# A change to a kernel

A Trainium2 kernel in Tile for eight cores. Each change is traced through the code before it is run; then its result is given, and at the end why.

## The reference

~~~python
import numpy as np
import jax
import jax.numpy as jnp
def _softmax(x, axis=-1):
    return jax.nn.softmax(x, axis=axis)
def _gelu(x):
    return jax.nn.gelu(x, approximate=True)
def _silu(x):
    return jax.nn.silu(x)
def _sigmoid(x):
    return jax.nn.sigmoid(x)
def _layernorm(x, axis=-1, eps=1e-05):
    m = jnp.mean(x, axis=axis, keepdims=True)
    v = jnp.var(x, axis=axis, keepdims=True)
    return (x - m) / jnp.sqrt(v + eps)
def _scatter_add(tgt, idx, src, axis=0):
    return tgt.at[idx].add(src)
def _segment_sum(src, seg, n):
    return jax.ops.segment_sum(src, seg, n)
kernel_name = 'mk_cond_resid_d1_seqx_r4_d7d879'
def setup_float32(seed: int=0):
    np.random.seed(seed)
    _w = jnp.asarray
    def _rec_inputs():
        import jax
        import jax.numpy as jnp
        _rk = jax.random.key(0)
        x = -0.0005207 + 1.001 * jax.random.normal(jax.random.fold_in(_rk, 1), (16, 256, 256), jnp.float32)
        _lenS = 256 - jax.random.randint(jax.random.fold_in(_rk, 7), (16,), 0, max(1, 256 // 4) + 1, jnp.int32)
        _lenS2 = 256 - jax.random.randint(jax.random.fold_in(_rk, 8), (16,), 0, max(1, 256 // 4) + 1, jnp.int32)
        fside_Bx8_0 = jax.random.uniform(jax.random.fold_in(_rk, 11), (16, 8), jnp.float32, 0.0, 0.556406)
        condB_sharedgateprob = jax.random.uniform(jax.random.fold_in(_rk, 12), (16,), jnp.float32, 0.0, 0.794948)
        return (x, fside_Bx8_0, condB_sharedgateprob)
    x, fside_Bx8_0, condB_sharedgateprob = _rec_inputs()
    def _L0_cond_setup():
        import jax, jax.numpy as jnp
        import numpy as np
        E, B, S, D, F = (8, 2, 256, 256, 1024)
        key = jax.random.key(0)
        ks = jax.random.split(key, 9)
        sc_d = 1.0 / np.sqrt(D)
        sc_f = 1.0 / np.sqrt(F)
        hidden_states = jax.random.normal(ks[0], (B, S, D), dtype=jnp.float32)
        gating_probs = jax.nn.softmax(jax.random.normal(ks[1], (B, E), dtype=jnp.float32), axis=-1)
        shared_gate_prob = jax.nn.sigmoid(jax.random.normal(ks[2], (B, 1), dtype=jnp.float32))
        Wg = jax.random.normal(ks[3], (E, D, F), dtype=jnp.float32) * sc_d
        Wu = jax.random.normal(ks[4], (E, D, F), dtype=jnp.float32) * sc_d
        Wd = jax.random.normal(ks[5], (E, F, D), dtype=jnp.float32) * sc_f
        Sg = jax.random.normal(ks[6], (D, F), dtype=jnp.float32) * sc_d
        Su = jax.random.normal(ks[7], (D, F), dtype=jnp.float32) * sc_d
        Sd = jax.random.normal(ks[8], (F, D), dtype=jnp.float32) * sc_f
        return {'hidden_states': hidden_states, 'gating_probs': gating_probs, 'shared_gate_prob': shared_gate_prob, 'Wg': Wg, 'Wu': Wu, 'Wd': Wd, 'Sg': Sg, 'Su': Su, 'Sd': Sd}
    _L0_cond_all = _L0_cond_setup()
    _L0_cond_in = {k: v for k, v in _L0_cond_all.items() if k in ('Wg', 'Wu', 'Wd', 'Sg', 'Su', 'Sd')}
    del _L0_cond_all
    return {'x': x, 'fside_Bx8_0': fside_Bx8_0, 'condB_sharedgateprob': condB_sharedgateprob, 'L0_cond_Wg': _L0_cond_in['Wg'], 'L0_cond_Wu': _L0_cond_in['Wu'], 'L0_cond_Wd': _L0_cond_in['Wd'], 'L0_cond_Sg': _L0_cond_in['Sg'], 'L0_cond_Su': _L0_cond_in['Su'], 'L0_cond_Sd': _L0_cond_in['Sd']}
def reference_float32(x, fside_Bx8_0, condB_sharedgateprob, L0_cond_Wg, L0_cond_Wu, L0_cond_Wd, L0_cond_Sg, L0_cond_Su, L0_cond_Sd):
    import jax
    import jax.numpy as jnp
    def _L0_cond_ref(hidden_states, gating_probs, shared_gate_prob, Wg, Wu, Wd, Sg, Su, Sd):
        import jax, jax.numpy as jnp
        import numpy as np
        E, B, S, D, F = (8, 2, 256, 256, 1024)
        h = hidden_states
        g = jnp.einsum('bsd,edf->ebsf', h, Wg)
        u = jnp.einsum('bsd,edf->ebsf', h, Wu)
        expert_outs = jnp.einsum('ebsf,efd->ebsd', jax.nn.silu(g) * u, Wd)
        expert_output = jnp.einsum('be,ebsd->bsd', gating_probs, expert_outs)
        shared = jnp.einsum('bsf,fd->bsd', jax.nn.silu(h @ Sg) * (h @ Su), Sd)
        sg = shared_gate_prob[:, :, None]
        return (1.0 - sg) * expert_output + sg * shared
    x = x + _L0_cond_ref(x, fside_Bx8_0, condB_sharedgateprob[:, None], L0_cond_Wg, L0_cond_Wu, L0_cond_Wd, L0_cond_Sg, L0_cond_Su, L0_cond_Sd)
    return x
_drawn_inputs = setup_float32
def setup_float32(seed=0):
    import zlib
    import numpy as np
    out = dict(_drawn_inputs(seed))
    spreads = {}
    factors = {}
    for name, (base, spread) in spreads.items():
        noise = np.random.default_rng([zlib.crc32(name.encode()), seed]).standard_normal(out[name].shape)
        drawn = base * np.exp(spread * noise) if base else spread * noise
        out[name] = jnp.asarray(drawn.astype(out[name].dtype))
    for name, factor in factors.items():
        out[name] = (out[name] * factor).astype(out[name].dtype)
    return out
def setup_inputs():
    return {k: jnp.asarray(v).astype(jnp.bfloat16) for k, v in setup_float32(0).items()}
def reference(**inputs):
    out = reference_float32(**{k: v.astype(jnp.float32) for k, v in inputs.items()})
    return jax.tree.map(lambda v: v.astype(jnp.bfloat16), out)
~~~

## The kernel

This version passes the check below.

~~~python
from contextlib import ExitStack
from concourse import mybir, masks
from concourse.libnrt import PhysicalAddress, logical_to_physical_core_id
from concourse.kernels.custom_comms.operand import get_peer_info
BF = mybir.dt.bfloat16
F32 = mybir.dt.float32
ACT = mybir.ActivationFunctionType
ALU = mybir.AluOpType
ENG = mybir.EngineType
E, F, D = 9, 1024, 256
GROUPS = [list(range(8))]
QUARTERS = [slice(d, d + 64) for d in (0, 128, 64, 192)]
LAG = (5, 6)
TOKENS = (256, 192, 64)
TAIL = 24
LEAD = 1
def input_shard_spec():
    s = ("core_a", "core_b", "hbm")
    return {"x": (s, None, None), "fside_Bx8_0": (s, None), "condB_sharedgateprob": (s,)}
def gather_to_rank0(tc, cc, pieces, waits):
    for arm in tc.SwitchCoreId([ENG.Pool, ENG.SP]):
        node = arm.pa.node_id
        base = arm.logical - arm.logical % 8
        r = arm.logical - base
        pa0 = PhysicalAddress.from_phys(logical_to_physical_core_id(base, node), node_id=node)
        if r:
            peer = get_peer_info(arm.pa, pa0)
            for sem, _, parts, _ in pieces:
                for src, dst in parts:
                    cc.remote_dma(dst(r), src, remote_sem=sem, local_sem=sem, pid=pa0.pnc,
                                  routing_id=pa0.rid, dma_engine_mask=peer.peer_dma_mask)
            for sem, _, parts, _ in pieces:
                cc.wait_inc(sem, bin(peer.peer_dma_mask).count("1") * len(parts),
                            acquire_for_writing=[src for src, _ in parts], block_collective=True)
        else:
            total = 0
            for k in range(1, 8):
                pk = PhysicalAddress.from_phys(logical_to_physical_core_id(base + k, node), node_id=node)
                total += bin(get_peer_info(pk, pa0).peer_dma_mask).count("1")
            for k, piece in enumerate(pieces):
                piece[3](True)
                if k == 0:
                    cc.wait_entry_barrier(synchronizes=[p[1] for p in pieces])
                for sem, sent in waits:
                    if sent[-1] is piece:
                        cc.wait_inc(sem, total * sum(len(p[2]) for p in sent), acquire=[p[1] for p in sent])
                        for p in sent:
                            p[3](False)
def kernel(tc, ins, outs):
    nc = tc.nc
    out = outs[0].rearrange("b s d -> (b s) d").rearrange("(r n) d -> n r d", r=8)
    xrows = ins["x"].rearrange("b s d -> (b s) d")
    x = ins["x"].rearrange("b s d -> (b s) d").rearrange("(q p) d -> p q d", p=128)
    Wg, Wu, Wd = ins["L0_cond_Wg"], ins["L0_cond_Wu"], ins["L0_cond_Wd"]
    Sg, Su, Sd = ins["L0_cond_Sg"], ins["L0_cond_Su"], ins["L0_cond_Sd"]
    with ExitStack() as ctx:
        const = ctx.enter_context(tc.sbuf_pool(name="const", bufs=1))
        work = ctx.enter_context(tc.sbuf_pool(name="work", bufs=5))
        pairs = ctx.enter_context(tc.sbuf_pool(name="pairs", bufs=3))
        keep = ctx.enter_context(tc.sbuf_pool(name="keep", bufs=1))
        pg = ctx.enter_context(tc.psum_pool(name="pg", bufs=3))
        pu = ctx.enter_context(tc.psum_pool(name="pu", bufs=3))
        pacc = ctx.enter_context(tc.psum_pool(name="pacc", bufs=2))
        xs = const.tile([128, 2, D], BF, name="xs")
        wg = [const.tile([128, 2, F], BF, name=f"wg{e}") for e in range(E)]
        wu = [const.tile([128, 2, F], BF, name=f"wu{e}") for e in range(E)]
        wd = [const.tile([128, 8, D], BF, name=f"wd{e}") for e in range(E)]
        gsrc = [(Wg[e] if e < 8 else Sg).rearrange("(c p) f -> p c f", p=128) for e in range(E)]
        usrc = [(Wu[e] if e < 8 else Su).rearrange("(c p) f -> p c f", p=128) for e in range(E)]
        dsrc = [(Wd[e] if e < 8 else Sd).rearrange("(c p) f -> p c f", p=128) for e in range(E)]
        gp = const.tile([128, 2, 8], BF, name="gp")
        sg = const.tile([128, 2], BF, name="sg")
        ident = const.tile([128, 128], BF, name="ident")
        warm = const.tile([128, 128], BF, name="warm")
        xq0 = const.tile([128, D], BF, name="xq0")
        xq1 = const.tile([128, 128], BF, name="xq1")
        every = [const.tile([128, 7, 2, D], BF, name=f"every{p}") for p in range(2)]
        every_q = [const.tile([32, 7, D], BF, name=f"every_q{i}") for i in range(2)]
        arrivals = (*every_q[::-1], *every[::-1])
        def load_gu(e, lo, hi):
            f = slice(lo * 128, hi * 128)
            nc.sync.dma_start(out=wg[e][:, :, f], in_=gsrc[e][:, :, f])
            nc.sync.dma_start(out=wu[e][:, :, f], in_=usrc[e][:, :, f])
        def load_d(e, lo, hi):
            nc.sync.dma_start(out=wd[e][:, lo:hi], in_=dsrc[e][:, lo:hi])
        xT = const.tile([128, 2, 2, 128], BF, name="xT")
        xT2 = const.tile([128, 2, 256], BF, name="xT2")
        with tc.manual_schedule(engines={ENG.SP, ENG.Pool, ENG.Activation}):
            nc.gpsimd.dma_start(out=gp[:].rearrange("p b e -> p (b e)"),
                                in_=ins["fside_Bx8_0"].rearrange("b e -> (b e)").partition_broadcast(128))
            nc.gpsimd.dma_start(out=sg[:], in_=ins["condB_sharedgateprob"][:].partition_broadcast(128))
            masks.make_identity(nc, ident[:])
            nc.sync.dma_start(out=xs[:, 0], in_=x[:, 0])
            load_gu(0, 0, 2)
            nc.sync.dma_start_transpose(out=xT[:, 1], in_=xrows[128:256])
            nc.vector.memset(warm[:], 0.0)
            nc.vector.memset(xq0[96:128], 0.0)
            nc.scalar.activation(out=wg[0][:, 0, 256:257], in_=warm[:, 0:1], func=ACT.Silu)
            nc.scalar.dma_start(out=wg[0][:, :, 256:512], in_=gsrc[0][:, :, 256:512])
            nc.scalar.dma_start(out=wu[0][:, :, 256:512], in_=usrc[0][:, :, 256:512])
            load_gu(0, 4, 6)
            load_gu(0, 6, 8)
            load_gu(1, 0, 2)
            load_d(0, 0, 4)
            load_gu(1, 2, 4)
            load_gu(1, 4, 6)
            load_d(0, 4, 8)
            load_gu(1, 6, 8)
            for e in range(2, 4):
                for c in range(0, 8, 4):
                    load_gu(e, c, c + 4)
                    load_d(e - 1, c, c + 4)
            for e in range(4, E + 1):
                for c in range(0, 8, 4 if e == 8 else 8):
                    if e < E:
                        load_gu(e, c, c + (4 if e == 8 else 8))
                for c in range(0, 8, 4):
                    load_d(e - 1, c, c + 4)
                if e == 6:
                    for q in range(2):
                        nc.sync.dma_start_transpose(out=xT2[:, :, q * 128:q * 128 + 128],
                                                    in_=xrows[256 + q * 128:384 + q * 128])
                    for q in range(1, 2):
                        nc.sync.dma_start(out=xs[:, q], in_=x[:, q])
                    nc.sync.dma_start(out=xq0[64:96], in_=xrows[448:480])
                    for dh in range(2):
                        nc.sync.dma_start(out=xq1[64 + dh * 32:96 + dh * 32],
                                          in_=xrows[480:512, dh * 128:(dh + 1) * 128])
        coef = const.tile([128, 2, E], F32, name="coef")
        om = const.tile([128, 2], F32, name="om")
        hsum, wsum, hpair = {}, {}, {}
        h2 = keep.tile([128, 8 * E, TOKENS[2]], BF, name="h2")
        sm = const.tile([128, 7, 128], F32, name="sm")
        r = [const.tile([128, 128], F32, name=f"r{i}") for i in range(4)]
        def sum_weights(w, v, eng):
            eng.tensor_add(out=w[:, :, 0:2], in0=v[:, :, :, 0:128], in1=v[:, :, :, 128:256])
            eng.tensor_sub(out=w[:, :, 2:4].rearrange("p i a d -> p i (a d)"), in0=v[:, :, 0], in1=v[:, :, 1])
            eng.tensor_add(out=w[:, :, 4], in0=v[:, :, 0, 0:128], in1=v[:, :, 1, 128:256])
        def sum_weights_half(n):
            w = pairs.tile([128, 2, 5, 128], BF, name="wsum", bufs=5)
            e, c = divmod(n % 18 * 4, 8)
            sum_weights(w, wd[e][:, c:c + 4].rearrange("p (i j) d -> p i j d", j=2),
                        nc.gpsimd if n in (19, 21, 27, 29, 31, 33, 35) else nc.vector)
            wsum[n] = w
        def sum_hidden_half(n):
            t = pairs.tile([128, 2, 5, 128], BF, name="hsum", bufs=5)
            h, m = hpair[n], TOKENS[n // 18] // 2
            nc.vector.tensor_add(out=t[:, :, 0:2, 0:m], in0=h[:, :, 0].rearrange("p i (a d) -> p i a d", a=2),
                                 in1=h[:, :, 1].rearrange("p i (a d) -> p i a d", a=2))
            nc.vector.tensor_sub(out=t[:, :, 2:4, 0:m], in0=h[:, :, :, m:2 * m], in1=h[:, :, :, 0:m])
            nc.vector.tensor_add(out=t[:, :, 4, 0:m], in0=h[:, :, 0, 0:m], in1=h[:, :, 1, m:2 * m])
            hsum[n] = t
        def down_products(p, k):
            n, i = divmod(p * 36 + k, 2)
            e, c = divmod(k * 2, 8)
            m = TOKENS[p] // 2
            h, t, w = hpair[n][:, i], hsum[n][:, i, :, 0:m], wsum[n][:, i]
            ha, hb = h[:, 0, 0:m], h[:, 1, m:2 * m]
            ba, bb = wd[e][:, c, 0:128], wd[e][:, c + 1, 128:256]
            if k == 0:
                m_acc[p] = [pacc.tile([128, 4, 128], F32, name=f"m{p}{i}", tag="acc") for i in range(2)]
            for m1, (a, b) in enumerate(((t[:, 4], w[:, 4]), (hb, w[:, 2]), (t[:, 0], bb), (t[:, 3], w[:, 1]),
                                         (t[:, 1], ba), (ha, w[:, 3]), (t[:, 2], w[:, 0]))):
                dst = m_acc[p][m1 // 4][:, m1 % 4]
                if p:
                    dst, a, b = dst[:, 0:m], b, a
                nc.tensor.matmul(dst, a, b, start=k == 0 and m1 % 4 == 0, stop=k == 35, skip_group_check=True)
        m_acc = {}
        def take_products(p):
            m = 128 if p == 0 else TOKENS[p] // 2
            for i in range(2):
                n = 4 - i
                nc.scalar.copy(out=sm[:, 4 * i:4 * i + n, 0:m], in_=m_acc[p][i][:, 0:n, 0:m])
        def combine_products(p, xb, yb):
            m = 128 if p == 0 else TOKENS[p] // 2
            m1, n4, m5, n7, m2, m3, m6 = [sm[:, i, 0:m] for i in range(7)]
            c11, c12, c21, c22 = [t[:, 0:m] for t in r]
            v = nc.vector
            w = nc.gpsimd if p else v
            yield lambda: v.tensor_sub(out=c11, in0=m1, in1=n4)
            yield lambda: w.tensor_add(out=c12, in0=m3, in1=m5)
            yield lambda: w.tensor_sub(out=c21, in0=m2, in1=n4)
            yield lambda: w.tensor_sub(out=c22, in0=m1, in1=m2)
            yield lambda: v.tensor_sub(out=c11, in0=c11, in1=m5)
            yield lambda: w.tensor_add(out=c22, in0=c22, in1=m3)
            yield lambda: w.tensor_add(out=yb(1, 0), in0=c21, in1=xb(1, 0))
            yield lambda: w.tensor_add(out=yb(0, 1), in0=c12, in1=xb(0, 1))
            yield lambda: v.tensor_sub(out=c11, in0=c11, in1=n7)
            yield lambda: w.tensor_add(out=c22, in0=c22, in1=m6)
            yield lambda: v.tensor_add(out=yb(0, 0), in0=c11, in1=xb(0, 0))
            yield lambda: w.tensor_add(out=yb(1, 1), in0=c22, in1=xb(1, 1))
        items = [(p, e, c0) for p in range(2) for e in range(E) for c0 in range(0, 8, 2)]
        items += [(2, e, c0) for e in range(E) for c0 in range(0, 8, 4)]
        b = [(2, e, c0) for e in range(E) for c0 in range(0, 8, 2)]
        state = {}
        def project(dst, w, it, q=None):
            p, e, c0 = it
            xt = (lambda k: xT[:, :, k], lambda k: xT2[:, k, 0:192], lambda k: xT2[:, k, 192:256])[p]
            if it == (0, 0, 0):
                for k in range(2):
                    for j in range(2):
                        nc.tensor.matmul(dst[:, j, q * 128:(q + 1) * 128], w[:, k, j * 128:(j + 1) * 128],
                                         xT[:, q, k], start=j + k + q == 0, stop=k == 1, skip_group_check=True)
                return
            for j in range(dst.shape[1]):
                for k in range(2):
                    nc.tensor.matmul(dst[:, j, :], w[:, k, (c0 + j) * 128:(c0 + j + 1) * 128],
                                     xt(k), start=k == 0, stop=k == 1)
        def gate_up(it):
            p, e, c0 = it
            n = TOKENS[p]
            g = pg.tile([128, 2, 256], F32, name="g")[:].rearrange("p j t -> p (j t)")
            u = pu.tile([128, 2, 256], F32, name="u")[:].rearrange("p j t -> p (j t)")
            s = work.tile([128, 2, 256], BF, name="s")[:].rearrange("p j t -> p (j t)")
            v = work.tile([128, 2, 256], BF, name="v")[:].rearrange("p j t -> p (j t)")
            g, u, s, v = [t[:, 0:(4 if p == 2 else 2) * n].rearrange("p (j t) -> p j t", t=n) for t in (g, u, s, v)]
            if it == (0, 0, 0):
                for q in range(2):
                    project(g, wg[e], it, q)
                    project(u, wu[e], it, q)
            else:
                project(g, wg[e], it)
            nc.scalar.activation(out=s, in_=g, func=ACT.Silu)
            if it != (0, 0, 0):
                project(u, wu[e], it)
            if p == 2:
                h = h2[:, e * 8 + c0:e * 8 + c0 + 4]
                nc.vector.scalar_tensor_tensor(out=h, in0=u, scalar=coef[:, 1, e:e + 1], in1=s,
                                               op0=ALU.mult, op1=ALU.mult)
                for c in range(0, 4, 2):
                    state[p, e, c0 + c] = h[:, c:c + 2]
            else:
                k, i = divmod(p * 36 + c0 // 2 + e * 4, 2)
                if i == 0:
                    hpair[k] = pairs.tile([128, 2, 2, 256], BF, name="hpair", bufs=5)[:, :, :, 0:n]
                h = hpair[k][:, i]
                nc.scalar.activation(out=v, in_=u, func=ACT.Copy, scale=coef[:, p, e:e + 1])
                nc.vector.tensor_mul(out=h, in0=s, in1=v)
                if i:
                    sum_hidden_half(k)
                    sum_weights_half(k)
                state[it] = h
        def down_by_fours(pair, acc, t):
            for i, it in enumerate(pair):
                p, e, c0 = it
                h = state[it]
                for j in range(2):
                    o = i * 64 + j * 32
                    nc.tensor.matmul(acc[o:o + 32, :], h[:, j, t:t + 32], wd[e][:, c0 + j, :],
                                     start=e == 0 and c0 < 4, stop=e == E - 1 and c0 >= 4, skip_group_check=True)
        def down_last_quarter(lo, hi, late, t):
            chunks = [(it, j) for it in b for j in range(2)]
            first, rest = chunks[:-TAIL], chunks[-TAIL:]
            n = len(first) // 2 - LEAD
            work = []
            for g in range(4):
                rows = slice(g * 32, (g + 1) * 32)
                dh = slice(g % 2 * 128, (g % 2 + 1) * 128)
                side = first[:n] if g < 2 else first[n:]
                work.append([((lo, hi)[g // 2][rows, :], c, dh, i == 0, i == len(side) - 1) for i, c in enumerate(side)]
                            + [(late[g // 2][rows, :], c, QUARTERS[g], i == 0, i == TAIL - 1)
                               for i, c in enumerate(rest)])
            busy = [0] * 4
            while any(work):
                g = min((g for g in range(4) if work[g]), key=lambda g: (busy[g], g))
                dst, ((p, e, c0), j), d, start, stop = work[g].pop(0)
                nc.tensor.matmul(dst, state[p, e, c0][:, j, t:t + 32], wd[e][:, c0 + j, d], start=start, stop=stop,
                                 skip_group_check=True)
                busy[g] += d.stop - d.start
        y = const.tile([128, 2, D], BF, name="y")
        yT = const.tile([128, 2, TOKENS[1]], BF, name="yT")
        y1 = const.tile([128, 2, D], BF, name="y1")
        def finish(cc, p, ys):
            ev = every[p]
            blocks = [(q, slice(0, min(128, TOKENS[p] - q * 128))) for q in range(2)]
            def store(own):
                for q, o in blocks:
                    rows = out[p * 256 + q * 128:p * 256 + q * 128 + o.stop]
                    if own:
                        nc.sync.dma_start(out=rows[:, 0], in_=ys[o, q])
                    else:
                        nc.sync.dma_start(out=rows[:, 1:8], in_=ev[o, :, q])
            if p == 0:
                parts = [(ys.rearrange("p q d -> p (q d)"), lambda r: ev[:, r - 1].rearrange("p q d -> p (q d)"))]
            else:
                parts = [(ys[o, q], lambda r, q=q, o=o: ev[o, r - 1, q]) for q, o in blocks]
            return cc.sems[p], ev[:].rearrange("p r q d -> p r (q d)"), parts, store
        def finish_third_quarter(cc, acc):
            part = const.tile([64, D], F32, name="part_q0")
            sums = [const.tile([32, D], F32, name=f"sum_q0{i}") for i in range(2)]
            yq = const.tile([32, D], BF, name="yq0")
            ev, rows = every_q[0], out[448:480]
            nc.vector.tensor_add(out=part[:], in0=acc[64:128], in1=xq0[64:128])
            for i in range(2):
                o = slice(i * 32, (i + 1) * 32)
                nc.vector.tensor_add(out=sums[i][:], in0=acc[o], in1=part[o])
            nc.vector.tensor_add(out=yq[:], in0=sums[0][:], in1=sums[1][:])
            def store(own):
                if own:
                    nc.gpsimd.dma_start(out=rows[:, 0], in_=yq[:])
                else:
                    nc.sync.dma_start(out=rows[:, 1:8], in_=ev[:])
            return cc.sems[2], ev[:], [(yq[:], lambda r: ev[:, r - 1])], store
        def fold_last_quarter(lo, hi):
            part = const.tile([64, 128], F32, name="part_q1")
            early = const.tile([128, 64], F32, name="early_q1")
            for c in range(0, 128, 64):
                nc.vector.tensor_add(out=part[:, c:c + 64], in0=hi[64:128, c:c + 64], in1=xq1[64:128, c:c + 64])
            for i in range(2):
                d = slice(i * 64, (i + 1) * 64)
                nc.vector.tensor_add(out=early[d], in0=lo[0:64, d], in1=part[:, d])
            return early
        def finish_last_quarter(cc, late, early):
            yq = const.tile([128, 64], BF, name="yq1")
            ev, rows = every_q[1], out[480:512]
            for i in range(2):
                rs = slice(i * 64, (i + 1) * 64)
                nc.vector.tensor_add(out=yq[rs], in0=late[i][rs], in1=early[rs])
            parts = [(yq[k * 32:(k + 1) * 32], d) for k, d in enumerate(QUARTERS)]
            own = const.tile([32, D], BF, name="own_q1")
            for src, d in parts:
                nc.vector.tensor_copy(out=own[:, d], in_=src)
            def store(mine):
                if mine:
                    nc.gpsimd.dma_start(out=rows[:, 0], in_=own[:])
                else:
                    nc.sync.dma_start(out=rows[:, 1:8], in_=ev[:])
            return cc.sems[3], ev[:], [(src, lambda r, d=d: ev[:, r - 1, d]) for src, d in parts], store
        with tc.manual_schedule(engines={ENG.PE, ENG.DVE, ENG.Activation}):
            dummy = pu.tile([128, 512], F32, name="dummy", tag="u")
            def warmup(n):
                for _ in range(n):
                    nc.tensor.matmul(dummy[:, 0:128], warm[:], warm[:], start=True, stop=True)
            warmup(17)
            for c in range(2):
                pt = pg.tile([128, 128], BF, name=f"pt{c}", tag="g")
                nc.tensor.transpose(pt[:], xs[:, 0, c * 128:(c + 1) * 128], ident[:])
                nc.vector.tensor_copy(out=xT[:, 0, c], in_=pt[:])
            warmup(3)
            nc.vector.tensor_scalar(out=om[:], in0=sg[:], scalar1=-1.0, scalar2=1.0, op0=ALU.mult, op1=ALU.add)
            for blk in range(2):
                nc.vector.tensor_scalar(out=coef[:, blk, 0:8], in0=gp[:, blk, :], scalar1=om[:, blk:blk + 1],
                                        scalar2=None, op0=ALU.mult)
            nc.vector.tensor_copy(out=coef[:, :, 8], in_=sg[:])
            combine = [combine_products(0, lambda t, d: xs[:, t, d * 128:(d + 1) * 128],
                                        lambda t, d: y[:, t, d * 128:(d + 1) * 128]),
                       combine_products(1, lambda t, d: xT2[:, d, t * 96:(t + 1) * 96],
                                        lambda t, d: yT[:, d, t * 96:(t + 1) * 96])]
            for i, it in enumerate(items):
                gate_up(it)
                if it == (0, 7, 0):
                    for t in arrivals:
                        head = t[0:1].rearrange("p r q d -> p (r q d)") if len(t.shape) == 4 else \
                            t[0:1].rearrange("p r d -> p (r d)")
                        nc.gpsimd.tensor_copy(out=head[:, 0:1], in_=state[0, 7, 0][0:1, 0, 0:1])
                    cc = ctx.enter_context(tc.collective(replica_groups=GROUPS, sems=4,
                                                         shared_outs=[t[:] for t in arrivals]))
                for p in range(2):
                    k = i - LAG[p] - 36 * p
                    if 0 <= k < 36:
                        down_products(p, k)
                    if k == 35:
                        take_products(p)
                    if k > 35:
                        for _ in range(2):
                            for step in combine[p]:
                                step()
                                break
                if i == 46:
                    first = finish(cc, 0, y[:])
                    gather_to_rank0(tc, cc, [first], [(first[0], [first])])
                if i == 60:
                    nc.tensor.addr_align(256, offset=250)
            pt = pg.tile([128, 2, D], BF, name="y1t", tag="g")
            for d in range(2):
                for t in range(0, TOKENS[1], 32):
                    o = t % 128
                    nc.tensor.transpose(pt[o:o + 32, t // 128, d * 128:(d + 1) * 128], yT[:, d, t:t + 32], ident[:])
            for q in range(2):
                o = slice(0, min(128, TOKENS[1] - q * 128))
                nc.scalar.copy(out=y1[o, q], in_=pt[o, q])
            second = finish(cc, 1, y1[:])
            gather_to_rank0(tc, cc, [second], [(second[0], [second])])
            acc = pacc.tile([128, D], F32, name="acc_q0", tag="acc")
            for i in range(0, 36, 2):
                down_by_fours(b[i:i + 2], acc, 0)
            third = finish_third_quarter(cc, acc)
            lo, hi = [pg.tile([128, 128], F32, name=f"acc_q1{n}", tag="g") for n in ("lo", "hi")]
            late = [pu.tile([128, 64], F32, name=f"acc_q1{n}", tag="u") for n in range(2)]
            down_last_quarter(lo, hi, late, 32)
            early = fold_last_quarter(lo, hi)
            last = finish_last_quarter(cc, late, early)
            nc.sync.clobber_nop(outs=[nc.sync.lower_ap(every[0][:])])
            gather_to_rank0(tc, cc, [third, last], [(p[0], [p]) for p in (third, last)])
~~~

## The check

Each version is built for the chip and then run in the instruction-level simulator with its race detector on. The run must end, and the outputs must be finite and agree with the reference within bounds. A version can fail by a data race, a semaphore race, a deadlock, NaN or inf, wrong values, a read of memory that it has not written, or a refusal by the build. The simulator fills memory that was never written with NaN and refuses most reads of bytes that still belong to an earlier tile. Tile gives a tile its slot at its first write; tiles of one tag take their slots in the order in which the code first writes them, while other ready work may be reordered; a deadlock over slots is found when the kernel is built.

## Change 1, to the kernel above

~~~diff
--- before.py
+++ after.py
@@ -12,6 +12,20 @@
 QUARTERS = [slice(d, d + 64) for d in (0, 128, 64, 192)]
 LAG = (5, 6)
 TOKENS = (256, 192, 64)
+H_SUMS = [[(9, 0, 2, 1), (10, 4, 5, 1)], [(11, 5, 7, 1), (12, 6, 8, 1)], [(13, 2, 6, 1), (14, 7, 8, 1)], [(15, 0, 1, -1),
+          (16, 3, 4, -1)], [(17, 1, 10, 1)], [(18, 3, 9, 1)], [(19, 10, 9, 1)], [(20, 16, 12, -1)], [(21, 12, 5,
+          -1)], [(22, 14, 2, -1)], [(23, 14, 15, 1)]]
+W_SUMS = [[(6, 2, 3, -1), (7, 4, 5, -1)], [(8, 0, 4, 1), (9, 2, 5, 1)], [(10, 2, 4, 1), (11, 3, 5, 1)], [(12, 1, 6, 1)],
+          [(13, 0, 7, 1)], [(14, 0, 12, -1)], [(15, 13, 1, -1)], [(16, 1, 3, -1)]]
+PRODUCTS = [(17, 1), (11, 5), (18, 6), (19, 12), (20, 2), (21, 9), (13, 7), (5, 11), (12, 10), (22, 13), (23, 0), (9, 14),
+            (2, 15), (10, 16), (14, 8)]
+C_SUMS = [[15, 1, 9, 1], [16, 5, 15, 1], [17, 3, 13, -1], [18, 6, 16, 1], [19, 4, 14, -1], [20, 11, 17, 1], [21, 18, 20,
+          1], [22, 19, 21, 1], [23, 12, 2, -1], [24, 16, 17, 1], [25, 19, 23, 1], [26, 24, 25, 1], [27, 8, 10,
+          1], [28, 21, 27, -1], [29, 0, 1, 1], [30, 7, 13, 1], [31, 29, 30, -1], [32, 8, 14, 1], [33, 32, 18,
+          -1], [34, 7, 12, -1], [35, 14, 15, -1], [36, 34, 35, 1]]
+C_OUT = [(22, 1), (26, 1), (28, 1), (31, 1), (33, 1), (36, 1)]
+POOL_GROUPS = (0, 1, 2, 3, 4, 6, 8, 10)
+LAG3 = 7
 TAIL = 24
 LEAD = 1
 def input_shard_spec():
@@ -55,7 +69,7 @@
     Sg, Su, Sd = ins["L0_cond_Sg"], ins["L0_cond_Su"], ins["L0_cond_Sd"]
     with ExitStack() as ctx:
         const = ctx.enter_context(tc.sbuf_pool(name="const", bufs=1))
-        work = ctx.enter_context(tc.sbuf_pool(name="work", bufs=5))
+        work = ctx.enter_context(tc.sbuf_pool(name="work", bufs=4))
         pairs = ctx.enter_context(tc.sbuf_pool(name="pairs", bufs=3))
         keep = ctx.enter_context(tc.sbuf_pool(name="keep", bufs=1))
         pg = ctx.enter_context(tc.psum_pool(name="pg", bufs=3))
@@ -64,7 +78,8 @@
         xs = const.tile([128, 2, D], BF, name="xs")
         wg = [const.tile([128, 2, F], BF, name=f"wg{e}") for e in range(E)]
         wu = [const.tile([128, 2, F], BF, name=f"wu{e}") for e in range(E)]
-        wd = [const.tile([128, 8, D], BF, name=f"wd{e}") for e in range(E)]
+        wdall = const.tile([128, 8 * E, D], BF, name="wdall")
+        wd = [wdall[:, e * 8:(e + 1) * 8] for e in range(E)]
         gsrc = [(Wg[e] if e < 8 else Sg).rearrange("(c p) f -> p c f", p=128) for e in range(E)]
         usrc = [(Wu[e] if e < 8 else Su).rearrange("(c p) f -> p c f", p=128) for e in range(E)]
         dsrc = [(Wd[e] if e < 8 else Sd).rearrange("(c p) f -> p c f", p=128) for e in range(E)]
@@ -128,28 +143,87 @@
                                           in_=xrows[480:512, dh * 128:(dh + 1) * 128])
         coef = const.tile([128, 2, E], F32, name="coef")
         om = const.tile([128, 2], F32, name="om")
-        hsum, wsum, hpair = {}, {}, {}
-        h2 = keep.tile([128, 8 * E, TOKENS[2]], BF, name="h2")
-        sm = const.tile([128, 7, 128], F32, name="sm")
+        hsum, wsum, hpair, hsum3, wsum3 = {}, {}, {}, {}, {}
+        NH, NW, PRE = len([op for ins in H_SUMS for op in ins]), len([op for ins in W_SUMS for op in ins]), 2
+        sm = const.tile([128, 960], F32, name="sm")
+        sm7 = sm[:, 0:896].rearrange("p (i t) -> p i t", t=128)
+        sm15 = sm[:].rearrange("p (i t) -> p i t", t=64)
         r = [const.tile([128, 128], F32, name=f"r{i}") for i in range(4)]
         def sum_weights(w, v, eng):
             eng.tensor_add(out=w[:, :, 0:2], in0=v[:, :, :, 0:128], in1=v[:, :, :, 128:256])
             eng.tensor_sub(out=w[:, :, 2:4].rearrange("p i a d -> p i (a d)"), in0=v[:, :, 0], in1=v[:, :, 1])
             eng.tensor_add(out=w[:, :, 4], in0=v[:, :, 0, 0:128], in1=v[:, :, 1, 128:256])
         def sum_weights_half(n):
-            w = pairs.tile([128, 2, 5, 128], BF, name="wsum", bufs=5)
+            if n % 2 == 0:
+                wsum[-1] = pairs.tile([128, NW * 256], BF, name="wsum", bufs=2)
+            w = wsum[-1][:, n % 2 * 1280:n % 2 * 1280 + 1280].rearrange("p (i k d) -> p i k d", i=2, k=5)
             e, c = divmod(n % 18 * 4, 8)
             sum_weights(w, wd[e][:, c:c + 4].rearrange("p (i j) d -> p i j d", j=2),
-                        nc.gpsimd if n in (19, 21, 27, 29, 31, 33, 35) else nc.vector)
+                        nc.vector)
             wsum[n] = w
         def sum_hidden_half(n):
-            t = pairs.tile([128, 2, 5, 128], BF, name="hsum", bufs=5)
+            t = pairs.tile([128, 15 * 128], BF, name="hsum", bufs=3)[:, 0:1280].rearrange("p (i k d) -> p i k d", i=2, k=5)
             h, m = hpair[n], TOKENS[n // 18] // 2
             nc.vector.tensor_add(out=t[:, :, 0:2, 0:m], in0=h[:, :, 0].rearrange("p i (a d) -> p i a d", a=2),
                                  in1=h[:, :, 1].rearrange("p i (a d) -> p i a d", a=2))
             nc.vector.tensor_sub(out=t[:, :, 2:4, 0:m], in0=h[:, :, :, m:2 * m], in1=h[:, :, :, 0:m])
             nc.vector.tensor_add(out=t[:, :, 4, 0:m], in0=h[:, :, 0, 0:m], in1=h[:, :, 1, m:2 * m])
             hsum[n] = t
+        def emit_sum(eng, ins, block, slot, base):
+            def term(i):
+                idx = [op[i] for op in ins]
+                if len(idx) == 1:
+                    return block(slice(idx[0], idx[0] + 1)) if idx[0] < base else slot(slice(idx[0] - base, idx[0] - base + 1))
+                return block(slice(idx[0], idx[1] + 1, idx[1] - idx[0]))
+            lo = ins[0][0] - base
+            f = eng.tensor_add if ins[0][3] > 0 else eng.tensor_sub
+            f(out=slot(slice(lo, lo + len(ins))), in0=term(1), in1=term(2))
+        def weight_steps(g):
+            if g == 3:
+                w = keep.tile([128, 8 * E * TOKENS[2]], BF, name="h2")[:, 0:NW * 256]
+            elif g in POOL_GROUPS:
+                w = pairs.tile([128, NW * 256], BF, name="wpre", bufs=PRE)[:]
+            else:
+                w = pairs.tile([128, NW * 256], BF, name="wsum", bufs=2)[:]
+            w = w.rearrange("p (i t d) -> p i t d", t=2, d=128)
+            v = wdall[:, g * 6:g * 6 + 6].rearrange("p (t k) (j d) -> p (k j) t d", t=2, j=2)
+            wsum3[g] = (v, w)
+            for ins in W_SUMS:
+                yield lambda ins=ins: emit_sum(nc.gpsimd if g in POOL_GROUPS else nc.vector, ins,
+                                               lambda sl: v[:, sl], lambda sl: w[:, sl], 6)
+        def hidden_sums(g):
+            h = hpair[1, g][:].rearrange("p (t k) (i d) -> p (k i) t d", t=2, i=3)
+            t = pairs.tile([128, NH * 128], BF, name="hsum", bufs=3)[:].rearrange("p (i t d) -> p i t d", t=2, d=64)
+            hsum3[g] = (h, t)
+            for ins in H_SUMS:
+                emit_sum(nc.vector, ins, lambda sl: h[:, sl], lambda sl: t[:, sl], 9)
+        def down_group(g, part):
+            if g == part == 0:
+                m_acc[1] = [pacc.tile([128, 8, 64], F32, name=f"m1{i}", tag="acc") for i in range(2)]
+            todo = [(tr, m) for tr in range(2) for m in range(15)]
+            (h, t), (v, w) = hsum3[g], wsum3[g]
+            for tr, m in todo[part * 10:part * 10 + 10]:
+                a, b = PRODUCTS[m]
+                a = h[:, a, tr] if a < 9 else t[:, a - 9, tr]
+                b = v[:, b, tr] if b < 6 else w[:, b - 6, tr]
+                nc.tensor.matmul(m_acc[1][m // 8][:, m % 8], b, a, start=g + tr == 0 and m % 8 == 0,
+                                 stop=g == 11 and tr == 1, skip_group_check=True)
+        def take_group():
+            for i in range(2):
+                n = 8 - i
+                nc.scalar.copy(out=sm15[:, 8 * i:8 * i + n], in_=m_acc[1][i][:, 0:n])
+        def combine_group():
+            csum = pairs.tile([128, NW * 128], F32, name="csum", tag="wsum", bufs=2)[:].rearrange("p (i t) -> p i t", t=64)
+            def ref(i):
+                return sm15[:, i] if i < 15 else csum[:, i - 15]
+            for d, x0, x1, sign in C_SUMS:
+                yield lambda: (nc.vector.tensor_add if sign > 0 else nc.vector.tensor_sub)(
+                    out=ref(d), in0=ref(x0), in1=ref(x1))
+            for k, (i, sign) in enumerate(C_OUT):
+                t, d = divmod(k, 2)
+                o = slice(t * 64, (t + 1) * 64)
+                yield lambda: (nc.vector.tensor_add if sign > 0 else nc.vector.tensor_sub)(
+                    out=yT[:, d, o], in0=xT2[:, d, o], in1=ref(i))
         def down_products(p, k):
             n, i = divmod(p * 36 + k, 2)
             e, c = divmod(k * 2, 8)
@@ -170,10 +244,10 @@
             m = 128 if p == 0 else TOKENS[p] // 2
             for i in range(2):
                 n = 4 - i
-                nc.scalar.copy(out=sm[:, 4 * i:4 * i + n, 0:m], in_=m_acc[p][i][:, 0:n, 0:m])
+                nc.scalar.copy(out=sm7[:, 4 * i:4 * i + n, 0:m], in_=m_acc[p][i][:, 0:n, 0:m])
         def combine_products(p, xb, yb):
             m = 128 if p == 0 else TOKENS[p] // 2
-            m1, n4, m5, n7, m2, m3, m6 = [sm[:, i, 0:m] for i in range(7)]
+            m1, n4, m5, n7, m2, m3, m6 = [sm7[:, i, 0:m] for i in range(7)]
             c11, c12, c21, c22 = [t[:, 0:m] for t in r]
             v = nc.vector
             w = nc.gpsimd if p else v
@@ -224,19 +298,27 @@
             if it != (0, 0, 0):
                 project(u, wu[e], it)
             if p == 2:
+                if "h2" not in state:
+                    state["h2"] = keep.tile([128, 8 * E * TOKENS[2]], BF, name="h2")[:].rearrange("p (c t) -> p c t", t=TOKENS[2])
+                h2 = state["h2"]
                 h = h2[:, e * 8 + c0:e * 8 + c0 + 4]
                 nc.vector.scalar_tensor_tensor(out=h, in0=u, scalar=coef[:, 1, e:e + 1], in1=s,
                                                op0=ALU.mult, op1=ALU.mult)
                 for c in range(0, 4, 2):
                     state[p, e, c0 + c] = h[:, c:c + 2]
             else:
-                k, i = divmod(p * 36 + c0 // 2 + e * 4, 2)
-                if i == 0:
-                    hpair[k] = pairs.tile([128, 2, 2, 256], BF, name="hpair", bufs=5)[:, :, :, 0:n]
-                h = hpair[k][:, i]
+                k, i = divmod(c0 // 2 + e * 4, 2 + p)
+                if i == 0 and p == 0:
+                    hpair[k] = pairs.tile([128, 1152], BF, name="hpair", bufs=4)[:, 0:1024].rearrange(
+                        "p (i j t) -> p i j t", i=2, j=2)
+                elif i == 0:
+                    hpair[1, k] = pairs.tile([128, 1152], BF, name="hpair", bufs=4)[:].rearrange("p (c t) -> p c t", t=192)
+                h = hpair[1, k][:, 2 * i:2 * i + 2] if p else hpair[k][:, i]
                 nc.scalar.activation(out=v, in_=u, func=ACT.Copy, scale=coef[:, p, e:e + 1])
                 nc.vector.tensor_mul(out=h, in0=s, in1=v)
-                if i:
+                if p and i == 2:
+                    hidden_sums(k)
+                elif p == 0 and i:
                     sum_hidden_half(k)
                     sum_weights_half(k)
                 state[it] = h
@@ -286,15 +368,15 @@
                 parts = [(ys[o, q], lambda r, q=q, o=o: ev[o, r - 1, q]) for q, o in blocks]
             return cc.sems[p], ev[:].rearrange("p r q d -> p r (q d)"), parts, store
         def finish_third_quarter(cc, acc):
-            part = const.tile([64, D], F32, name="part_q0")
-            sums = [const.tile([32, D], F32, name=f"sum_q0{i}") for i in range(2)]
+            part = work.tile([128, D], F32, name="part_q0", tag="s")[0:64]
+            sums = [work.tile([128, D], F32, name=f"sum_q0{i}", tag="s")[0:32] for i in range(2)]
             yq = const.tile([32, D], BF, name="yq0")
             ev, rows = every_q[0], out[448:480]
-            nc.vector.tensor_add(out=part[:], in0=acc[64:128], in1=xq0[64:128])
+            nc.vector.tensor_add(out=part, in0=acc[64:128], in1=xq0[64:128])
             for i in range(2):
                 o = slice(i * 32, (i + 1) * 32)
-                nc.vector.tensor_add(out=sums[i][:], in0=acc[o], in1=part[o])
-            nc.vector.tensor_add(out=yq[:], in0=sums[0][:], in1=sums[1][:])
+                nc.vector.tensor_add(out=sums[i], in0=acc[o], in1=part[o])
+            nc.vector.tensor_add(out=yq[:], in0=sums[0], in1=sums[1])
             def store(own):
                 if own:
                     nc.gpsimd.dma_start(out=rows[:, 0], in_=yq[:])
@@ -344,8 +426,7 @@
             nc.vector.tensor_copy(out=coef[:, :, 8], in_=sg[:])
             combine = [combine_products(0, lambda t, d: xs[:, t, d * 128:(d + 1) * 128],
                                         lambda t, d: y[:, t, d * 128:(d + 1) * 128]),
-                       combine_products(1, lambda t, d: xT2[:, d, t * 96:(t + 1) * 96],
-                                        lambda t, d: yT[:, d, t * 96:(t + 1) * 96])]
+                       combine_group()]
             for i, it in enumerate(items):
                 gate_up(it)
                 if it == (0, 7, 0):
@@ -355,17 +436,34 @@
                         nc.gpsimd.tensor_copy(out=head[:, 0:1], in_=state[0, 7, 0][0:1, 0, 0:1])
                     cc = ctx.enter_context(tc.collective(replica_groups=GROUPS, sems=4,
                                                          shared_outs=[t[:] for t in arrivals]))
-                for p in range(2):
-                    k = i - LAG[p] - 36 * p
-                    if 0 <= k < 36:
-                        down_products(p, k)
-                    if k == 35:
-                        take_products(p)
-                    if k > 35:
-                        for _ in range(2):
-                            for step in combine[p]:
-                                step()
-                                break
+                k = i - LAG[0]
+                if 0 <= k < 36:
+                    down_products(0, k)
+                if k == 35:
+                    take_products(0)
+                if k > 35:
+                    for _ in range(2):
+                        for step in combine[0]:
+                            step()
+                            break
+                g, part = divmod(i - 36 - LAG3, 3)
+                if 0 <= g < 12:
+                    down_group(g, part)
+                    if (g, part) == (11, 2):
+                        take_group()
+                if g >= 12:
+                    for _ in range(4):
+                        for step in combine[1]:
+                            step()
+                            break
+                if it[0] == 0 and it[1] in (2, 3, 4, 5) and it[2] == 0:
+                    for step in weight_steps(it[1] - 2):
+                        step()
+                if i >= 36 and (i - 36) % 3 == 1:
+                    g = (i - 36) // 3 + 1
+                    if g < 12 and g not in wsum3:
+                        for step in weight_steps(g):
+                            step()
                 if i == 46:
                     first = finish(cc, 0, y[:])
                     gather_to_rank0(tc, cc, [first], [(first[0], [first])])
~~~

### Trace

1. Hunks in order.
 - New tables H_SUMS, W_SUMS, PRODUCTS, C_SUMS, C_OUT, POOL_GROUPS and LAG3.
 - `work` goes from 5 to 4 buffers (tags s, v).
 - The nine `wd` tiles become views of `wdall`.
 - `h2` becomes a `keep` tag with two tiles; `sm` becomes 960 floats with views `sm7` and `sm15`.
 - `wsum` has 2 slots of 2816 bf16, `hsum` 3 of 1920, `hpair` 4 of 1152, and `wpre` 2 of 2816.
 - New `weight_steps`, `hidden_sums`, `down_group`, `take_group` and `combine_group` (PSUM tag acc, `csum` in tag wsum).
 - `part_q0` and `sum_q0*` move to tag s; the item loop is re-timed.

2. Algebra. With h[3k+i] and w[2k+j], the target is C[i,j] = Σk h[3k+i]·w[2k+j]. From the tables: t15=m1+m9, t16=m5+t15, t17=m3−m13=(h0+h2)(w1+w2−w3)+(h4+h5)w2, t18=m6+t16, t19=m4−m14, t20=m11+t17=(h0+h2)w0+(h4+h5)w2, t21=t18+t20.
 - t22=t19+t21 leaves h0w0+h3w2+h6w4, which is C00.
 - t26=t16+t17+t19+t23 leaves h0w1+h3w3+h6w5, C01.
 - t28=t21−(m8+m10) leaves h1w0+h4w2+h7w4, C10.
 - t31=(m0+m1)−(m7+m13) leaves h1w1+h4w3+h7w5, C11.
 - t33=m8+m14−t18 leaves h2w0+h5w2+h8w4, C20.
 - t36=(m7−m12)+(m14−t15) leaves h2w1+h5w3+h8w5, C21.
 All six match, and C_OUT lists them in (token, d) order, as `t, d = divmod(k, 2)` needs.

3. Views. `hpair[1, k]` is six chunks of 192 tokens; "(t k) (i d) -> (k i) t d" merges strides 192 and 64 into nine blocks. `wdall[:, g*6:g*6+6]` merges 256 and 128 into six. Pair slices such as (0,4) give `slice(0, 5, 4)`, two elements; every pair has a positive step and only block indices. NH is 15 and NW is 11, so indices 9..23 and 6..16 fit. Operands keep three free dims, the same rank as `sum_weights` used on both engines before the change, and Pool touches SBUF only.

4. PSUM. m runs over two tiles of 8×64 floats, one bank each. `start=g + tr == 0 and m % 8 == 0` fires at m=0 and m=8, the first write in each bank. The Trainium skill's PSUM page says this clears the bank's bits over the written quadrants, so the other columns overwrite once, then add. For tr 0, part 0 issues m 0..9 and part 1 issues m 10..14, so neither start comes late. `take_group` reads 8 and 7 columns, all written. `m_acc[0]` is copied out at i=40, before the bank is reused at i=43.

5. Does `sm15` overwrite products still needed? `combine[0]` runs two steps per item from i=41 to 46, twelve in all; `take_group` is at i=43+35=78. The final combine has 28 steps at four per item from i=79, so it ends at i=85, inside the 90 items, before the `yT` transposes.

6. Slots on the manually ordered engines, first write against last reader.
 - hsum: n is written at 2n+1, n−3 was last read at 2n; group g at 38+3g, g−3 at 36+3g.
 - hpair: n at 2n, n−4 read at 2n−2; g at 36+3g, g−4 at 33+3g. The crossing cases 36, 39, 42, 45 follow 34, 36, 38, 40.
 - wsum: tile q at 4q+1, q−2 read at 4q. Groups 5, 7, 9, 11 come at 49, 55, 61, 67; g=9 follows g=5's last read at 60, and g=11 follows 66. `csum` at 79 follows g=9 at 72.
 These are cross-engine dependencies that Tile waits on, and each one points backward.

7. Pool. `weight_steps(2)` is emitted at i=16 as the third `wpre` tile; its slot belongs to g=0, whose last reader is `down_group(0, 2)` at i=45. Can this stall something earlier? The Pool copies at i=28 read `state[0, 7, 0]`, in hpair 14, whose slot is taken at i=36 by `hpair[1, 0]`. With Pool in code order the chain would be: copy behind g=2, g=2 behind PE at 45, PE behind DVE at 36; it closes to a cycle if DVE at 36 has to wait for the copy.

8. The enclosing line is `with tc.manual_schedule(engines={ENG.PE, ENG.DVE, ENG.Activation})`, which leaves Pool out; only the earlier block lists Pool. Ready work on Pool may thus be taken ahead of a slotless tile. Group 3 (in `keep`) and the copies have their operands ready, so they can go first and hpair 14 is released. That would break such a cycle, though the scheduler's source is not shown.

9. The remaining Pool tiles: g=4, 6, 8, 10 are emitted at 46, 52, 58, 64 and need g=1, 2, 4, 6 finished at 48, 51, 57, 63; PE needs them at 55, 61, 67, 73. The gather at i=46 needs `y` from DVE only, so it and g=2 (due at 49) form no circle.

10. `keep` tag h2, one slot: g=3 is last read at i=54; the second tile is first written at i=72 in `gate_up`, on DVE after the Pool tile in code order. The g=3 view covers 2816 of 4608 elements. No byte of the second tile is read before its item writes it.

11. Tag s: `part_q0` and two sums are 1024 bytes each, equal to s. There are four slots, and the earlier s tiles are read by DVE items already issued. The written rows 0:64 and 0:32 are the only ones read.

12. Space in bytes per partition.
 - const: weights 110592, xs 1024, small inputs 1344, arrivals 21504, xT and xT2 2048, coef and om 128, sm 3840, r 2048, y/yT/y1 2816, tail tiles 1920: 147264.
 - work 8192; pairs 11264+11520+11264+9216=43264; keep 9216.
 Total 207936. The Trainium skill's SBUF page gives about 208 KiB usable, leaving about 4,900.

13. Precision: four-term bf16 sums add some rounding on 192 of 256 rows, while the products accumulate in fp32 and the combination is fp32. The residual x dominates the output, so a bounds failure is possible but unlikely.

14. Weighing. No certain fault was found. The riskiest access is the third `wpre` write, closed by Pool's absence from the `manual_schedule` engine list; a slot deadlock at build is the main residual, with space and rounding behind it. The forecast is a pass.

Verdict before the run: it passes the check (chance of passing: 77 in 100).

### Result

The version passed the check.

## Why change 1 passed

A near version gave wrong values:

~~~text
AssertionError: relative error 2.872107e-01 > 2e-2
assert 0.28721066932056266 < 0.02
~~~

From that version to this one:

~~~diff
--- before.py
+++ after.py
@@ -13,16 +13,16 @@
 LAG = (5, 6)
 TOKENS = (256, 192, 64)
-H_SUMS = [[(9, 3, 4, 1), (10, 6, 7, 1)], [(11, 2, 7, 1), (12, 5, 8, 1)], [(13, 0, 2, -1), (14, 3, 7, -1)], [(15, 1, 4,
-          1), (16, 5, 7, 1)], [(17, 1, 9, 1)], [(18, 11, 8, -1)], [(19, 17, 13, 1)], [(20, 12, 10, -1)], [(21,
-          15, 5, -1)], [(22, 0, 10, -1)], [(23, 2, 10, -1)]]
-W_SUMS = [[(6, 0, 2, -1), (7, 1, 3, -1)], [(8, 0, 4, 1), (9, 4, 5, 1)], [(10, 1, 2, 1), (11, 2, 3, 1)], [(12, 0, 1, 1),
-          (13, 1, 5, 1)], [(14, 7, 9, -1)], [(15, 6, 14, 1)], [(16, 7, 5, -1)], [(17, 1, 4, -1)]]
-PRODUCTS = [(10, 8), (14, 6), (9, 2), (18, 9), (17, 10), (19, 1), (20, 4), (1, 11), (16, 14), (21, 7), (7, 15), (22, 12),
-            (5, 16), (2, 13), (23, 17)]
-C_SUMS = [[15, 2, 4, -1], [16, 8, 12, -1], [17, 5, 15, 1], [18, 10, 16, -1], [19, 0, 11, 1], [20, 14, 17, 1], [21, 19,
-          20, -1], [22, 7, 13, 1], [23, 17, 22, 1], [24, 1, 2, 1], [25, 18, 24, 1], [26, 7, 9, 1], [27, 12, 15,
-          1], [28, 26, 27, 1], [29, 0, 6, 1], [30, 29, 18, -1], [31, 3, 6, 1], [32, 13, 14, -1], [33, 16, 31,
-          1], [34, 32, 33, -1]]
-C_OUT = [(21, 1), (23, 1), (25, 1), (28, -1), (30, 1), (34, 1)]
+H_SUMS = [[(9, 0, 2, 1), (10, 4, 5, 1)], [(11, 5, 7, 1), (12, 6, 8, 1)], [(13, 2, 6, 1), (14, 7, 8, 1)], [(15, 0, 1, -1),
+          (16, 3, 4, -1)], [(17, 1, 10, 1)], [(18, 3, 9, 1)], [(19, 10, 9, 1)], [(20, 16, 12, -1)], [(21, 12, 5,
+          -1)], [(22, 14, 2, -1)], [(23, 14, 15, 1)]]
+W_SUMS = [[(6, 2, 3, -1), (7, 4, 5, -1)], [(8, 0, 4, 1), (9, 2, 5, 1)], [(10, 2, 4, 1), (11, 3, 5, 1)], [(12, 1, 6, 1)],
+          [(13, 0, 7, 1)], [(14, 0, 12, -1)], [(15, 13, 1, -1)], [(16, 1, 3, -1)]]
+PRODUCTS = [(17, 1), (11, 5), (18, 6), (19, 12), (20, 2), (21, 9), (13, 7), (5, 11), (12, 10), (22, 13), (23, 0), (9, 14),
+            (2, 15), (10, 16), (14, 8)]
+C_SUMS = [[15, 1, 9, 1], [16, 5, 15, 1], [17, 3, 13, -1], [18, 6, 16, 1], [19, 4, 14, -1], [20, 11, 17, 1], [21, 18, 20,
+          1], [22, 19, 21, 1], [23, 12, 2, -1], [24, 16, 17, 1], [25, 19, 23, 1], [26, 24, 25, 1], [27, 8, 10,
+          1], [28, 21, 27, -1], [29, 0, 1, 1], [30, 7, 13, 1], [31, 29, 30, -1], [32, 8, 14, 1], [33, 32, 18,
+          -1], [34, 7, 12, -1], [35, 14, 15, -1], [36, 34, 35, 1]]
+C_OUT = [(22, 1), (26, 1), (28, 1), (31, 1), (33, 1), (36, 1)]
 POOL_GROUPS = (0, 1, 2, 3, 4, 6, 8, 10)
 LAG3 = 7
~~~

The near version broke the agreement between the tables and the block order. `rearrange("p (t k) (i d) -> p (k i) t d", t=2, i=3)` numbers hidden blocks 3k+i: contraction chunk outer, token block inner. Weight blocks are 2k+j.

The new tables match this order. Expanding C_OUT's first entry, t22 = t19+t21, the w0, w2, w4 and w5 terms collect to h0·w0+h3·w2+h6·w4, which is Σk h[3k]·w[2k].

The near version's tables are a consistent 15-product scheme for the other order. Its first output is m0+m11−m14−m5−m2+m4, which expands to h0·w0+h1·w2+h2·w4. Its second, m5+m2−m4+m7+m13, gives h0·w1+h1·w3+h2·w5. That is Σk h[3i+k]·w[2k+j], with token and chunk indices swapped. Only the tables differ, so it multiplied blocks from the wrong chunks for the 192-token part and stayed finite: the message is `0.28721066932056266 < 0.02`, a value error.

The deciding rule comes from the code: the tables' expansion must equal the block product under the view's own numbering. Relabelling only the near tables was not run.

On a chip. No chip run of this version is shown, and a pass in the simulator leaves that open.

The trace in hindsight. One count is off: step 13's "192 of 256 rows" holds only for the second half of the rows, since `TOKENS = (256, 192, 64)` sums to 512 rows on a core and the new scheme covers 192 of those; the forecast did not rest on it. Step 2 decided it: it expanded the tables under h[3k+i], w[2k+j], exactly what the near version violates. Recounted: 22 C_SUMS entries plus 6 outputs make 28 steps, four per item from 79 to 85; the space total of 207936 bytes leaves about 4,900.

The result settles the doubts of steps 7 and 8 about a slot deadlock with the third `wpre` tile, of step 12 about space, and of step 13 about the bounds. Step 8 rested partly on a scheduler not printed, and step 13's "dominates the output" was a guess.

To carry over. When a kernel replaces block products with a table-driven fast scheme, expand at least one off-corner and one corner output symbolically and check its block numbers against the rearrange that numbers the operands. A table that is valid for the transposed block order still gives finite, wrong values.
